# A change to a kernel

A Trainium2 kernel in raw Bass. Each change is traced through the code before it is run; then its result is given, and at the end why.

## The inputs

From the reference program:

~~~python
kernel_name = 'mk_gnn_preln_d1_gnn_r8_fca230'
_drawn_inputs = setup_inputs
def setup_inputs(seed: int=0):
    np.random.seed(seed)
    _w = jnp.asarray
    def _rec_inputs():
        import jax
        import jax.numpy as jnp
        _gk = jax.random.key(seed)
        x = -0.000202 + 1 * jax.random.normal(jax.random.fold_in(_gk, 1), (6250, 64), jnp.float32)
        _s = jax.random.randint(jax.random.fold_in(_gk, 2), (100000,), 0, 6250, jnp.int32)
        _d = jax.random.randint(jax.random.fold_in(_gk, 3), (100000,), 0, 6250, jnp.int32)
        _loop = jnp.arange(6250, dtype=jnp.int32)
        src = jnp.concatenate([_s, _d, _loop])
        dst = jnp.concatenate([_d, _s, _loop])
        _o = jnp.argsort(dst, stable=True)
        src = src[_o]
        dst = dst[_o]
        edge_attr_64 = -5.16925e-05 + 1.00005 * jax.random.normal(jax.random.fold_in(_gk, 11), (206250, 64), jnp.float32)
        return (x, src, dst, edge_attr_64)
    x, src, dst, edge_attr_64 = _rec_inputs()
    def _L0_gnn_setup():
        import jax, jax.numpy as jnp
        import numpy as np
        N_NODES = 12500
        N_EDGES = 200000
        D = 64
        key = jax.random.key(seed)
        ks = jax.random.split(key, 7)
        x = jax.random.normal(ks[0], (N_NODES, D), dtype=jnp.float32)
        edge_index = jax.random.randint(ks[1], (2, N_EDGES), 0, N_NODES, dtype=jnp.int64)
        edge_attr = jax.random.normal(ks[2], (N_EDGES, D), dtype=jnp.float32)
        s = 1.0 / np.sqrt(D)
        W1 = jax.random.normal(ks[3], (D, D), dtype=jnp.float32) * s
        b1 = jnp.zeros((D,), dtype=jnp.float32)
        W2 = jax.random.normal(ks[4], (D, D), dtype=jnp.float32) * s
        b2 = jnp.zeros((D,), dtype=jnp.float32)
        return {'x': x, 'edge_index': edge_index, 'edge_attr': edge_attr, 'W1': W1, 'b1': b1, 'W2': W2, 'b2': b2}
    _L0_gnn_all = _L0_gnn_setup()
    _L0_gnn_in = {k: v for k, v in _L0_gnn_all.items() if k in ('W1', 'b1', 'W2', 'b2')}
    del _L0_gnn_all
    return {'x': x, 'src': src, 'dst': dst, 'edge_attr_64': edge_attr_64, 'L0_gnn_W1': _L0_gnn_in['W1'], 'L0_gnn_b1': _L0_gnn_in['b1'], 'L0_gnn_W2': _L0_gnn_in['W2'], 'L0_gnn_b2': _L0_gnn_in['b2']}
def setup_inputs(seed=0):
    import zlib
    import numpy as np
    out = dict(_drawn_inputs(seed))
    spreads = {'L0_gnn_b1': (0.0, 0.8), 'L0_gnn_b2': (0.0, 0.8)}
    factors = {}
    for name, (base, spread) in spreads.items():
        noise = np.random.default_rng([zlib.crc32(name.encode()), seed]).standard_normal(out[name].shape)
        drawn = base * np.exp(spread * noise) if base else spread * noise
        out[name] = jnp.asarray(drawn.astype(out[name].dtype))
    for name, factor in factors.items():
        out[name] = (out[name] * factor).astype(out[name].dtype)
    return out
~~~

## The kernel

This version passes the check below. Parts that the changes do not touch are left out, as marked.

~~~python
from contextlib import ExitStack
import numpy as np
import concourse.bass as bass
from concourse import mybir
from concourse.alu_op_type import AluOpType as ALU
ACT = mybir.ActivationFunctionType
F32 = mybir.dt.float32
I32 = mybir.dt.int32
AX_X = mybir.AxisListType.X
P = 128
D = 64
EPS = 1e-5
N_NODES = 6250
N_EDGES = 206250
NODES_PER_PART = -(-N_NODES // P)
NODES_PAD = NODES_PER_PART * P
GROUP = 7
N_GROUPS = NODES_PER_PART // GROUP
assert N_GROUPS * GROUP == NODES_PER_PART
TILES_PER_CHUNK = 13
CHUNK = TILES_PER_CHUNK * P
N_CHUNKS = -(-N_EDGES // CHUNK)
EDGES_PAD = N_CHUNKS * CHUNK
SLOTS = 4
PAIR = 2
PAIRS = SLOTS // PAIR
TURNS = N_CHUNKS // SLOTS
assert TURNS * SLOTS == N_CHUNKS
MARGIN = 8
WIN = 64
AGG_COLS = MARGIN + NODES_PAD + WIN
BLOCK = 64
ENDS = 2
SEGMENT_STEPS = 3
N_BLOCKS = NODES_PAD // BLOCK
BANK = 512
TURN_ROWS = (4, GROUP - 4)
TURNS_BESIDE = ((0, 1, 2, 3), (4, 5), (6,), ())
FIRST_HALF = 4
NEAR_CHUNKS, FAR_CHUNKS = slice(0, 3 * SLOTS), slice(3 * SLOTS, N_CHUNKS)
PART = 192
FIRST_PART_TURN = 2
LOOP_PARTS = TURNS - FIRST_PART_TURN
LOOP_NODES = LOOP_PARTS * PART
LAST_NODES = 6048
END_PARTS = ((LOOP_NODES, LAST_NODES), (LAST_NODES, NODES_PAD))
END_COLS = NODES_PAD - LOOP_NODES
PENULT, LAST = LOOP_PARTS, LOOP_PARTS + 1
N_PARTS = LOOP_PARTS + len(END_PARTS)
LAST_CHUNK = -(-LAST_NODES * N_EDGES // (N_NODES * CHUNK)) + 1
assert LOOP_NODES < LAST_NODES and N_CHUNKS - SLOTS < LAST_CHUNK < N_CHUNKS
WEIGHT_LOADS = 6
PE_TILES = (4, 4, 4, 4)
PE_FIRST = (4, 4, 4, 4)
PE_MAX = max(PE_TILES)
PE_TURN = sum(PE_TILES)
CHUNKS_FREE = 2
CANDS_FREE = CHUNKS_FREE * PE_TILES[0]
assert PE_FIRST[-1] == PE_TILES[-1] and PE_MAX >= max(PE_FIRST)
CAND = GROUP
KEY_BLOCKS = N_GROUPS
DVE_BLOCKS = 2
KEYS_BEHIND = 1
POOL_LOW = 3
FIRST_NEAR = 1
NEAR_GROUPS = sum(len(g) for g in TURNS_BESIDE[:FIRST_NEAR + 1])
CAND_BANKS = 4
F16 = mybir.dt.float16
BF16 = mybir.dt.bfloat16
SCALE = 2048.0
assert D ** 0.5 * SCALE < 65504
ROUND = 1.5 * 2.0 ** 23
def pe_tiles(t, u):
    if isinstance(t, int):
        return PE_FIRST[u] if t == 0 else PE_TILES[u]
    return PE_TILES[u]
def pool_tiles(t, u):
    return TILES_PER_CHUNK - pe_tiles(t, u)
def pe_before(t, u, i=0):
    if isinstance(t, int):
        return sum(pe_tiles(c // SLOTS, c % SLOTS) for c in range(t * SLOTS + u)) + i
    return t * PE_TURN + (sum(PE_FIRST) - PE_TURN + sum(PE_TILES[:u]) + i)
def pool_through(t, u):
    if isinstance(t, int):
        return sum(pool_tiles(k, u) for k in range(t + 1))
    return t * pool_tiles(1, u) + pool_tiles(0, u)
def cand_bank(t, u, i):
    if isinstance(t, int) and t == 0:
        return (sum(PE_FIRST[:u]) + i + PE_TURN - sum(PE_FIRST)) % CAND_BANKS
    return (sum(PE_TILES[:u]) + i) % CAND_BANKS
def bank_uses_before(t, u, i):
    if isinstance(t, int):
        used = [pe_before(k // SLOTS, k % SLOTS, j) + 1 for k in range(t * SLOTS + u + 1)
                for j in range(pe_tiles(k // SLOTS, k % SLOTS))
                if (k < t * SLOTS + u or j < i) and cand_bank(k // SLOTS, k % SLOTS, j) == cand_bank(t, u, i)]
        return used[-1] if used else None
    place = sum(PE_TILES[:u]) + i
    same = [q for q in range(place) if q % CAND_BANKS == place % CAND_BANKS]
    if same:
        return pe_before(t, 0, same[-1] + 1)
    return pe_before(t, 0, [q for q in range(PE_TURN) if q % CAND_BANKS == place % CAND_BANKS][-1] + 1 - PE_TURN)
def build(nc, x_rows, x_t, src_t, src_keys, src_cands, dst_t, base_t, edges_t, w1, b1, w2, b2, out):
    h_table = nc.dram_tensor("h_table", [NODES_PAD, D], F32, kind="Internal").ap()
    h_store = h_table.rearrange("(a p b) d -> p a (b d)", a=N_GROUPS, p=P)
    key_table = nc.dram_tensor("key_table", [P, P * PE_MAX], F16, kind="Internal").ap()
    with ExitStack() as ctx:
        def sb(name, shape, dt=F32):
            return ctx.enter_context(nc.sbuf_tensor(name, shape, dt))
        def sem(name):
            return ctx.enter_context(nc.semaphore(name))
# ... lines 111 to 154 left out
        edge_pair = [sb(f"edge_pair{h}", [P, PAIR, TILES_PER_CHUNK, D]) for h in range(PAIRS)]
        idx = [idx_pair[u // PAIR][:, u % PAIR, :] for u in range(SLOTS)]
        edge = [edge_pair[u // PAIR][:, u % PAIR, :, :] for u in range(SLOTS)]
        gath = [sb(f"gath{u}", [P, TILES_PER_CHUNK, D]) for u in range(SLOTS)]
        parts = sb("parts", [P, ENDS, D, TILES_PER_CHUNK])
# ... lines 160 to 163 left out
        key_h = sb("key_h", [P, P * PE_MAX], F16)
        row_pick = sb("row_pick", [P, PAIR, P], F16)
        src_c = sb("src_c", [P, N_CHUNKS, PE_MAX], I32)
        cand_mask = sb("cand_mask", [P, N_CHUNKS * PE_MAX, CAND])
# ... lines 168 to 172 left out
        table_lo = sb("table_lo", [P, KEY_BLOCKS, D, CAND], F16)
        key_pair = [sb(f"key_pair{h}", [P, PAIR, P * PE_MAX], F16) for h in range(PAIRS)]
        key = [key_pair[u // PAIR][:, u % PAIR, :] for u in range(SLOTS)]
        keyhot = [sb(f"keyhot{i}", [P, KEY_BLOCKS, P * PE_MAX], F16) for i in range(2)]
        quot_k = [keyhot[0][:, 2 * i:2 * i + 2, :].rearrange("p a e -> p (a e)").bitcast(F32) for i in range(2)]
# ... lines 178 to 182 left out
        agg = sb("agg", [2 * D, AGG_COLS])
# ... lines 184 to 193 left out
        ps_edge = ctx.enter_context(nc.psum_tensor("ps_edge", [P, 2 * BANK], F32))
        ps = [ctx.enter_context(nc.psum_tensor(f"ps{i}", [P, BANK], F32)) for i in range(2)] + \
            [ps_edge[:, i * BANK:(i + 1) * BANK] for i in range(2)]
        edge_near = ps_edge[:, 0:TILES_PER_CHUNK * D].rearrange("p (r d) -> p r d", d=D)
        ps_cand = [ctx.enter_context(nc.psum_tensor(f"ps_cand{i}", [P, BANK], F32)) for i in range(CAND_BANKS)]
# ... lines 199 to 227 left out
        row_picked = sem("row_picked")
        masks_made = sem("masks_made")
        keys_spread = sem("keys_spread")
        table_hi_made = sem("table_hi_made")
        table_made = sem("table_made")
        key_loaded = [sem(f"key_loaded{h}") for h in range(PAIRS)]
        keyhot_ready = sem("keyhot_ready")
        cands_ready = sem("cands_ready")
        masked = sem("masked")
        selected = sem("selected")
        idx_loaded = [sem(f"idx_loaded{h}") for h in range(PAIRS)]
        edge_loaded = [sem(f"edge_loaded{h}") for h in range(PAIRS)]
        gathered = [sem(f"gathered{u}") for u in range(SLOTS)]
        slot_taken = sem("slot_taken")
        summed = sem("summed")
        edge_copied = sem("edge_copied")
        parted = sem("parted")
        ends_ready = sem("ends_ready")
        key_bias_made = sem("key_bias_made")
        key_distances = sem("key_distances")
        act_hots = sem("act_hots")
        onehot_ready = sem("onehot_ready")
        scattered = sem("scattered")
        accumulated = sem("accumulated")
        g_free = sem("g_free")
        g_idx_loaded = sem("g_idx_loaded")
        g_edge_loaded = sem("g_edge_loaded")
        g_gathered = sem("g_gathered")
        g_summed = sem("g_summed")
        g_msg = sem("g_msg")
        g_begun = sem("g_begun")
        g_onehot = sem("g_onehot")
        g_scattered = sem("g_scattered")
        g_step = sem("g_step")
        g_accumulated = sem("g_accumulated")
        layer1_done = sem("layer1_done")
        z1_ready = sem("z1_ready")
# ... lines 265 to 272 left out
        again_stored = sem("again_stored")
        def gather_rows(u, tiles, signal, released=None):
            for r in range(tiles):
                if released is not None and r in released:
                    nc.gpsimd.wait_ge(cands_ready, released[r])
                nc.gpsimd.indirect_dma_start(
                    out=gath[u][:, r, :], out_offset=None, in_=h_table,
                    in_offset=bass.IndirectOffsetOnAxis(ap=idx[u][:, r:r + 1], axis=0),
                ).then_inc(signal, 16)
        def first(t):
            return isinstance(t, int) and t == 0
        def back(t, u, n):
            turns = (n - u + SLOTS - 1) // SLOTS
            return t - turns, u - n + turns * SLOTS
        def near(t, u):
            return u > 0 or not first(t)
        def iota_grid(n):
            return iota_f[:, 0:n].unsqueeze(1).to_broadcast([P, TILES_PER_CHUNK, n])
        def alone(t, u):
            return isinstance(t, int) and (t, u) == (TURNS - 1, SLOTS - 1)
        def scatter_window(t, u):
            return ps[1][:, 0:WIN] if alone(t, u) else ps[0][:, u % PAIR * WIN:(u % PAIR + 1) * WIN]
        def scatter_ends(u, bank, signal):
            for k in range(ENDS):
                last = nc.tensor.matmul(bank[k * D:(k + 1) * D, :], ends[u][:, k, :], onehot[u][:, k, :],
                                        start=True, stop=True)
            last.then_inc(signal, 1)
        def scatter_strays(bank, signal):
            for r in range(TILES_PER_CHUNK):
                half = slice(r % 2 * D, r % 2 * D + D)
                last = nc.tensor.matmul(bank[half, 0:BLOCK], msg[:, r, :], stray_hot[:, r, :], start=(r < 2),
                                        stop=(r >= TILES_PER_CHUNK - 2))
            last.then_inc(signal, 1)
        def turn_bank(g, k):
            return g % 2 * len(TURN_ROWS) + k
        def centre(engine, g):
            return engine.tensor_tensor(x_a[:, group_rows(g), :], x_a[:, group_rows(g), :],
                                        row_mean[:, group_rows(g)].unsqueeze(2).to_broadcast([P, GROUP, D]),
                                        ALU.subtract)
        def group_rows(g):
            return slice(g * GROUP, (g + 1) * GROUP)
        def first_layer(nodes, n, out, done):
            nc.tensor.matmul(out, w1_sb[:, :], agg[:, bass.ds(nodes + MARGIN, n)], start=True,
                             stop=True).then_inc(done, 1)
        def first_relu(out, bank, ready):
            nc.scalar.activation(out, bank, ACT.Relu, bias=b1_sb[:, 0:1]).then_inc(ready, 1)
        def second_layer(z1, out, done):
            nc.tensor.matmul(out, w2_sb[:, :], z1, start=True, stop=True).then_inc(done, 1)
        def add_residual(out, x, bank, ready):
            nc.vector.scalar_tensor_tensor(out=out, in0=bank, scalar=b2_sb[:, 0:1], in1=x, op0=ALU.add,
                                           op1=ALU.add).then_inc(ready, 1)
        part_bank = [ps[1][0:D, k * PART:(k + 1) * PART] for k in range(2)]
        def end_cols(part):
            start, stop = END_PARTS[part - LOOP_PARTS]
            return slice(start - LOOP_NODES, stop - LOOP_NODES)
        def end_bank(part, layer):
            start, stop = END_PARTS[part - LOOP_PARTS]
            return ps_cand[2 * (part - LOOP_PARTS) + layer][0:D, 0:stop - start]
        def first_end_layer(part, done):
            first_layer(END_PARTS[part - LOOP_PARTS][0], END_PARTS[part - LOOP_PARTS][1] - END_PARTS[part - LOOP_PARTS][0],
                        end_bank(part, 0), done)
        block = ctx.enter_context(nc.Block())
        @block.sync
        def _(sp):
# ... lines 337 to 339 left out
            for h in range(PAIRS):
                sp.dma_start(idx_pair[h][:, :, :], src_t[:, h * PAIR:(h + 1) * PAIR, :]).then_inc(idx_loaded[h], 16)
            for h in range(PAIRS):
                sp.dma_start(edge_pair[h][:, :, :, :], edges_t[:, h * PAIR:(h + 1) * PAIR, :, :]
                             ).then_inc(edge_loaded[h], 16)
            for g in range(N_GROUPS):
                sp.wait_ge(h_ready, g + 1)
# ... lines 347 to 351 left out
            for h in range(1, PAIRS):
                sp.dma_start(key_pair[h][:, :, :].rearrange("p c e -> p (c e)"),
                             key_table[h * PAIR:(h + 1) * PAIR].rearrange("c e -> (c e)").partition_broadcast(P)
                             ).then_inc(key_loaded[h], 16)
            def load_pair(t, h):
                rows = bass.ds(t * SLOTS + h * PAIR, PAIR)
                end = (h + 1) * PAIR
                sp.wait_ge(keyhot_ready, t * SLOTS + (end - SLOTS))
                sp.wait_ge(act_hots, t * SLOTS + (end - SLOTS))
                sp.dma_start(key_pair[h][:, :, :].rearrange("p c e -> p (c e)"),
                             key_table[rows].rearrange("c e -> (c e)").partition_broadcast(P)
                             ).then_inc(key_loaded[h], 16)
                for u in range(h * PAIR, end):
                    sp.wait_ge(gathered[u], 16 * pool_through(t - 1, u) if isinstance(t, int) else
                               t * (16 * pool_tiles(1, u)) + 16 * (pool_tiles(0, u) - pool_tiles(1, u)))
                sp.dma_start(idx_pair[h][:, :, :], src_t[:, rows, :]).then_inc(idx_loaded[h], 16)
                sp.wait_ge(summed, t * SLOTS + end)
                sp.dma_start(edge_pair[h][:, :, :, :], edges_t[:, rows, :, :]).then_inc(edge_loaded[h], 16)
            sp.dma_start(b1_sb[:, :], b1).then_inc(weights_loaded, 16)
            for half in range(2):
# ... lines 372 to 388 left out
            def store_end(part, ready, count, stored):
                sp.wait_ge(ready, count)
                sp.dma_start(out[:, END_PARTS[part - LOOP_PARTS][0]:END_PARTS[part - LOOP_PARTS][1]],
                             end_out[:, end_cols(part)]).then_inc(stored, 16)
# ... lines 393 to 415 left out
        def _(pool):
            nc.gpsimd.iota(iota_i[:, :], [[1, P]], base=0, channel_multiplier=0).then_inc(iota_made, 1)
            nc.gpsimd.iota(iota_p[:, :], [[0, 1]], base=0, channel_multiplier=1).then_inc(iota_made, 1)
            nc.gpsimd.iota(key_iota_i[:, :], [[P, KEY_BLOCKS]], base=0, channel_multiplier=1).then_inc(iota_made, 1)
            part_ends = part_ends_i[:, :].rearrange("p (t u) -> p t u", u=SLOTS)
            nc.gpsimd.iota(part_ends[:, :, 0:1], [[PART, TURNS], [0, 1]], base=-PART, channel_multiplier=0
                           ).then_inc(part_ends_made, 1)
            nc.gpsimd.iota(part_ends[:, :, 1:SLOTS], [[PART, TURNS], [0, SLOTS - 1]], base=0, channel_multiplier=0
                           ).then_inc(part_ends_made, 1)
            for g in range(N_GROUPS):
                pool.wait_ge(mean_ready, g + 1)
                centre(nc.gpsimd, g).then_inc(centred, 1)
            pool.wait_ge(keys_loaded, 16)
            nc.gpsimd.tensor_scalar(quot_k[0], src_k[:, :], 1.0 / CAND, -(CAND // 2) / CAND, ALU.mult,
                                    ALU.add).then_inc(key_step, 1)
            pool.wait_ge(key_step, 1)
            nc.gpsimd.tensor_scalar(quot_k[1], quot_k[0], ROUND, None, ALU.add).then_inc(key_step, 1)
            pool.wait_ge(key_step, 2)
            nc.gpsimd.tensor_scalar(key_h[:, :], quot_k[1], -ROUND, None, ALU.add).then_inc(keys_made, 1)
            pool.wait_ge(h_stored, 16 * N_GROUPS)
            def gather_chunk(t, u):
                pool.wait_ge(idx_loaded[u // PAIR], t * 16 + 16)
                pool.wait_ge(summed, t * SLOTS + (u + 1))
                old_t, old_u = back(t, u, 2)
                n, m = pool_tiles(t, u), pe_tiles(old_t, old_u)
                gather_rows(u, n, gathered[u], {i * n // m: pe_before(old_t, old_u, i) + (1 + CANDS_FREE) for i in range(m)})
            pool.sem_inc(summed, SLOTS)
            pool.sem_inc(cands_ready, CANDS_FREE)
            for t in range(TURNS):
                for u in range(SLOTS):
                    gather_chunk(t, u)
            pool.wait_ge(flag_ready, 1)
            flag = pool.value_load(outside_i[0:1, 0:1], min_val=0, max_val=P)
            with pool.If(flag > 0):
                with pool.Fori(0, N_CHUNKS) as c:
                    pool.wait_ge(g_free, c + 1)
                    pool.wait_ge(g_idx_loaded, c * 16 + 16)
                    pool.sem_inc(slot_taken, 1)
                    gather_rows(0, TILES_PER_CHUNK, g_gathered)
        @block.scalar
        def _(act):
# ... lines 457 to 463 left out
            def mean(g):
                act.wait_ge(dve_sums, g + 1)
                nc.scalar.activation(row_mean[:, group_rows(g)], row_sum[:, group_rows(g)], ACT.Copy,
                                     scale=1.0 / D).then_inc(mean_ready, 1)
            def square(g):
                act.wait_ge(centred, g + 1)
                nc.scalar.activation(x_sq[:, group_rows(g), :], x_a[:, group_rows(g), :], ACT.Square
                                     ).then_inc(squared, 1)
            def deviation(groups):
                j = slice(groups[0] * GROUP, (groups[-1] + 1) * GROUP)
                act.wait_ge(summed_sq, groups[-1] + 1)
                nc.scalar.activation(row_std[:, j], row_ssq[:, j], ACT.Sqrt, bias=eps_col[:, 0:1],
                                     scale=1.0 / D).then_inc(std_ready, 1)
# ... lines 477 to 484 left out
            def spread_keys():
                for u in range(PAIR):
                    act.wait_ge(keys_spread, u + 1)
                    nc.scalar.activation(key[u], ps_cand[CAND_BANKS - 1 - u][:, 0:P * PE_MAX], ACT.Copy
                                         ).then_inc(key_loaded[0], 16 // PAIR)
            for g in range(N_GROUPS):
                act.wait_ge(h_ready, g + 1)
                nc.scalar.activation(table_hi[:, g, :, :], h_a[:, group_rows(g), :].rearrange("p b d -> p d b"),
                                     ACT.Copy, scale=SCALE).then_inc(table_hi_made, 1)
                if g == KEYS_BEHIND:
                    spread_keys()
            def zero_odd_half():
                act.wait_ge(ident_made, 1)
                nc.scalar.activation(agg[D:2 * D, :], iota_f[D:2 * D, 0:1].to_broadcast([D, AGG_COLS]), ACT.Copy,
                                     scale=0.0).then_inc(odd_half_zeroed, 1)
            agg_rows = agg[0:D, MARGIN:MARGIN + NODES_PAD].rearrange("d (a p b) -> d a b p", a=N_GROUPS, b=GROUP)
            def copy_turned(g):
                for k, n in enumerate(TURN_ROWS):
                    b = sum(TURN_ROWS[:k])
                    act.wait_ge(turned, g * len(TURN_ROWS) + k + 1)
                    nc.scalar.activation(agg_rows[:, g, b:b + n, :],
                                         ps[turn_bank(g, k)][0:D, 0:n * P].rearrange("d (b p) -> d b p", p=P),
                                         ACT.Copy).then_inc(turned_copied, 1)
            def copy_edges(t, u):
                act.wait_ge(edge_loaded[u // PAIR], t * 16 + 16)
                nc.scalar.activation(edge_near, edge[u], ACT.Copy).then_inc(edge_copied, 1)
            def compare_keys(t, u):
                n = pe_tiles(t, u) * P
                act.wait_ge(key_loaded[u // PAIR], t * 16 + 16)
                if u >= 2 or not first(t):
                    act.wait_ge(cands_ready, pe_before(*back(t, u, 1)) + CANDS_FREE)
                for a in range(DVE_BLOCKS, KEY_BLOCKS):
                    last = nc.scalar.activation(keyhot[u % 2][:, a, 0:n], key[u][:, P * PE_MAX - n:], ACT.Abs,
                                                bias=key_bias[:, a:a + 1])
                last.then_inc(key_distances, 1)
                act.wait_ge(key_distances, t * SLOTS + u)
                nc.scalar.activation(keyhot[u % 2][:, DVE_BLOCKS:, 0:n], keyhot[u % 2][:, DVE_BLOCKS:, 0:n], ACT.Relu,
                                     bias=hot_bias[:, 0:1], scale=-1.0 / SCALE).then_inc(act_hots, 1)
            def copy_next(t, u):
                act.wait_ge(parted, t * SLOTS + u)
                copy_edges(t, u)
            act.sem_inc(act_hots, 1)
            act.wait_ge(key_bias_made, 1)
            for u in range(SLOTS - 1):
# ... lines 529 to 542 left out
            for t in range(FIRST_PART_TURN, TURNS):
                for u in range(SLOTS):
# ... lines 545 to 547 left out
                    compare_keys(t, u)
                    copy_next(*back(t, u, 1))
            copy_next(TURNS - 1, SLOTS - 1)
            act.wait_ge(layer1_done, PENULT + 1)
# ... lines 552 to 566 left out
        def _(dve):
            steps = [0]
            def then(ins):
                steps[0] += 1
                ins.then_inc(dve_step, 1)
                dve.wait_ge(dve_step, steps[0])
# ... lines 573 to 576 left out
            nc.vector.tensor_copy(key_iota[:, :], key_iota_i[:, :])
            nc.vector.tensor_scalar(key_bias[:, :], key_iota_i[:, :], -1.0, None, ALU.mult).then_inc(key_bias_made, 1)
            nc.vector.tensor_copy(iota_pf[:, :], iota_p[:, :])
            then(nc.vector.tensor_copy(iota_f[:, :], iota_i[:, :]))
            nc.vector.tensor_scalar(ident[:, :], iota_f[:, :], iota_pf[:, 0:1], None,
                                    ALU.is_equal).then_inc(ident_made, 1)
            for u in range(PAIR):
                last = nc.vector.tensor_scalar(row_pick[:, u, :], iota_pf[:, 0:1].to_broadcast([P, P]), float(u), None,
                                               ALU.is_equal)
            last.then_inc(row_picked, 1)
            def quotient(out, steps_of, n):
                then(nc.vector.tensor_scalar(steps_of[0], n, 1.0 / CAND, -(CAND // 2) / CAND, ALU.mult, ALU.add))
                then(nc.vector.tensor_scalar(steps_of[1], steps_of[0], ROUND, None, ALU.add))
                return nc.vector.tensor_scalar(out, steps_of[1], -ROUND, None, ALU.add)
            def compare_keys(t, u):
                n = pe_tiles(t, u) * P
                dve.wait_ge(key_loaded[u // PAIR], t * 16 + 16)
                if u >= 2 or not first(t):
                    dve.wait_ge(cands_ready, pe_before(*back(t, u, 1)) + CANDS_FREE)
                for a in range(KEY_BLOCKS if first(t) and u == 0 else DVE_BLOCKS):
                    last = nc.vector.tensor_scalar(keyhot[u % 2][:, a, 0:n], key[u][:, P * PE_MAX - n:],
                                                   key_iota[:, a:a + 1], 1.0 / SCALE, ALU.is_equal, ALU.mult)
                last.then_inc(keyhot_ready, 1)
            for g in range(N_GROUPS):
                dve.wait_ge(x_loaded[g], 16)
                nc.vector.tensor_reduce(row_sum[:, group_rows(g)], x_a[:, group_rows(g), :], AX_X,
                                        ALU.add).then_inc(dve_sums, 1)
            def square_sums(g):
                dve.wait_ge(squared, g + 1)
                nc.vector.tensor_reduce(row_ssq[:, group_rows(g)], x_sq[:, group_rows(g), :], AX_X,
                                        ALU.add).then_inc(summed_sq, 1)
            def inverse(half, groups):
                j = slice(groups[0] * GROUP, (groups[-1] + 1) * GROUP)
                dve.wait_ge(std_ready, half + 1)
                then(nc.vector.reciprocal(row_rstd[:, j], row_std[:, j]))
            def scaled(g):
                nc.vector.scalar_tensor_tensor(
                    out=h_a[:, group_rows(g), :], in0=x_a[:, group_rows(g), :], scalar=0.0,
                    in1=row_rstd[:, group_rows(g)].unsqueeze(2).to_broadcast([P, GROUP, D]),
                    op0=ALU.max, op1=ALU.mult).then_inc(h_ready, 1)
# ... lines 617 to 635 left out
            def candidate_masks(t):
                n = SLOTS * PE_MAX
                return nc.vector.tensor_tensor(cand_mask[:, bass.ds(t * n, n), :],
                                               cand[:, bass.ds(t * SLOTS, SLOTS), :].rearrange("p c r -> p (c r)").unsqueeze(2)
                                               .to_broadcast([P, n, CAND]),
                                               iota_f[:, 0:CAND].unsqueeze(1).to_broadcast([P, n, CAND]),
                                               ALU.is_equal).then_inc(masks_made, 1)
            def candidate_numbers():
                then(nc.vector.tensor_copy(src_cf[:, :, :], src_c[:, :, :]))
                then(quotient(quot_c0[:, :, :], (quot_c0[:, :, :], quot_c1[:, :, :]), src_cf[:, :, :]))
                then(nc.vector.scalar_tensor_tensor(out=cand[:, :, :], in0=quot_c0[:, :, :], scalar=-float(CAND),
                                                    in1=src_cf[:, :, :], op0=ALU.mult, op1=ALU.add))
            def sides(chunks, k):
                r = k * (TILES_PER_CHUNK - 1)
                then(nc.vector.tensor_tensor(side[:, chunks, k, :], dst_i[:, chunks, :], dst_i[:, chunks, r:r + 1]
                                             .to_broadcast([P, chunks.stop - chunks.start, TILES_PER_CHUNK]),
                                             ALU.is_equal))
            def window_places(chunks):
                then(nc.vector.tensor_tensor(offset[:, chunks, :], dst_i[:, chunks, 0:TILES_PER_CHUNK:TILES_PER_CHUNK - 1],
                                             base_i[:, chunks].unsqueeze(2)
                                             .to_broadcast([P, chunks.stop - chunks.start, ENDS]), ALU.subtract))
                nc.vector.tensor_copy(place[:, chunks, 0], offset[:, chunks, 0])
                then(nc.vector.scalar_tensor_tensor(out=place[:, chunks, 1], in0=side[:, chunks, 0, TILES_PER_CHUNK - 1],
                                                    scalar=0.5, in1=offset[:, chunks, 1], op0=ALU.mult, op1=ALU.add))
            def covered_edges():
                then(nc.vector.tensor_tensor(stray[:, :, :], side[:, :, 0, :], side[:, :, 1, :], ALU.max))
            def least_covered():
                then(nc.vector.tensor_reduce(side_min[:, :], stray[:, :, :], mybir.AxisListType.XY, ALU.min))
            def outside_edges():
# ... lines 665 to 670 left out
                then(nc.vector.tensor_reduce(last_base[:, :], base_f[:, LAST_CHUNK:], AX_X, ALU.min))
                then(nc.vector.tensor_scalar(low[:, :], place_min[:, :], 0.0, None, ALU.is_lt))
                then(nc.vector.scalar_tensor_tensor(out=apart[:, :], in0=side_min[:, :], scalar=1.0,
                                                    in1=low[:, :], op0=ALU.is_lt, op1=ALU.max))
                then(nc.vector.scalar_tensor_tensor(out=outside_0[:, :], in0=place_max[:, :], scalar=float(WIN),
                                                    in1=apart[:, :], op0=ALU.is_ge, op1=ALU.max))
                then(nc.vector.scalar_tensor_tensor(out=outside_1[:, :], in0=least_room[:, :],
                                                    scalar=0.0, in1=outside_0[:, :],
                                                    op0=ALU.is_lt, op1=ALU.max))
                nc.vector.scalar_tensor_tensor(out=outside[:, :], in0=last_base[:, :],
                                               scalar=float(LAST_NODES + MARGIN), in1=outside_1[:, :],
                                               op0=ALU.is_lt, op1=ALU.max).then_inc(outside_ready, 1)
            def combine(t, u, between=None, ready=None):
                c = t * SLOTS + u
                if u > 0 or not first(t):
                    dve.wait_ge(selected, pe_before(t, u))
                dve.wait_ge(masks_made, t + 1)
                for i in range(pe_tiles(t, u)):
                    buf = cand_bank(t, u, i)
                    mask = cand_mask[:, bass.ds(c * PE_MAX + (PE_MAX - pe_tiles(t, u) + i), 1), :]
                    dve.wait_ge(cands_ready, pe_before(t, u, i) + (1 + CANDS_FREE))
                    nc.vector.tensor_tensor(picked[i][:, :, :],
                                            ps_cand[buf][:, 0:D * CAND].rearrange("p (d b) -> p d b", b=CAND),
                                            mask.to_broadcast([P, D, CAND]), ALU.mult).then_inc(masked, 1)
                    if ready is not None:
                        segment_step(i, *ready)
                    dve.wait_ge(masked, pe_before(t, u, i) + 1)
                    nc.vector.tensor_reduce(gath[u][:, pool_tiles(t, u) + i, :], picked[i][:, :, :], AX_X,
                                            ALU.add).then_inc(selected, 1)
                if between is not None:
                    dve.wait_ge(layer2_done, between - (FIRST_PART_TURN - 1))
                    dve.wait_ge(part_loaded, between * 16 - 16 * (FIRST_PART_TURN - 1))
                    add_residual(part_out[:, :], part_x[:, :], part_bank[1], out_ready)
                if ready is not None:
                    for step in range(pe_tiles(t, u), SEGMENT_STEPS):
                        segment_step(step, *ready)
                if u % 2 and not first(t):
                    dve.wait_ge(scattered, c - SLOTS + 1)
                nc.vector.tensor_tensor(onehot[u][:, :, :], iota_f[:, 0:WIN].unsqueeze(1).to_broadcast([P, ENDS, WIN]),
                                        place[:, bass.ds(c, 1), :].rearrange("p c k -> p (c k)").unsqueeze(2)
                                        .to_broadcast([P, ENDS, WIN]),
                                        ALU.is_equal).then_inc(onehot_ready, 1)
            def sum_edges(t, u):
                if near(t, u):
                    dve.wait_ge(edge_copied, t * SLOTS + u)
                else:
                    dve.wait_ge(edge_loaded[u // PAIR], t * 16 + 16)
                dve.wait_ge(gathered[u], 16 * pool_through(t, u) if isinstance(t, int) else
                            t * (16 * pool_tiles(1, u)) + 16 * pool_tiles(0, u))
                dve.wait_ge(selected, pe_before(t, u, pe_tiles(t, u)))
                if u > 0 or not first(t):
                    dve.wait_ge(parted, t * SLOTS + u)
                nc.vector.tensor_tensor(edge_near if near(t, u) else edge_sum, gath[u][:, :, :],
                                        edge_near if near(t, u) else edge[u], ALU.add).then_inc(summed, 1)
            def part_edges(t, u):
                dve.wait_ge(summed, t * SLOTS + (u + 1 + SLOTS))
                if u > 0 or not first(t):
                    dve.wait_ge(ends_ready, t * SLOTS + u)
                for k in range(ENDS):
                    last = nc.vector.scalar_tensor_tensor(
                        out=parts[:, k, :, :], in0=(edge_near if near(t, u) else edge_sum).rearrange("p r d -> p d r"),
                        scalar=0.0,
                        in1=side[:, bass.ds(t * SLOTS + u, 1), k, :].rearrange("p c r -> p (c r)").unsqueeze(1)
                        .to_broadcast([P, D, TILES_PER_CHUNK]), op0=ALU.max, op1=ALU.mult)
                last.then_inc(parted, 1)
            def add_parts(t, u):
                dve.wait_ge(parted, t * SLOTS + u + 1)
                nc.vector.tensor_reduce(ends[u][:, :, :], parts[:, :, :, :], AX_X, ALU.add).then_inc(ends_ready, 1)
            def segment_step(step, t, u):
                if step == 0:
                    sum_edges(t, u)
                elif step == 1:
                    part_edges(t, u)
                elif step == 2:
                    add_parts(t, u)
            def window_base(t, u):
                return dve.value_load(base_i[0:1, bass.ds(t * SLOTS + u, 1)], min_val=0, max_val=N_NODES - 1)
            def accumulate(t, u, base=None, scattered_through=0):
                if base is None:
                    base = window_base(t, u)
                dve.wait_ge(scattered, t * SLOTS + (u + 1 + scattered_through))
                dve.wait_ge(accumulated, t * SLOTS + u + 1)
                window = bass.ds(base + MARGIN, WIN)
                nc.vector.tensor_tensor(agg[:, window], agg[:, window],
                                        scatter_window(t, u), ALU.add).then_inc(accumulated, 1)
            def chunk(t, u, since=2, between=None, late=(6, 5)):
                if since > 0:
                    compare_keys(t, u)
                if u == 0:
                    candidate_masks(t)
                if u % 2:
                    for n in late:
                        accumulate(*back(t, u, n), scattered_through=n - late[-1])
                if since >= 1:
                    combine(*back(t, u, 1), between, back(t, u, 2) if since >= 2 else None)
            dve.wait_ge(meta_loaded, 16 * 3)
            candidate_numbers()
            candidate_masks(0)
            for k in range(ENDS):
                sides(NEAR_CHUNKS, k)
            window_places(NEAR_CHUNKS)
            compare_keys(0, 1)
            combine(0, 0)
            chunk(0, 2, late=())
            chunk(0, 3, late=())
            dve.wait_ge(odd_half_zeroed, 1)
            nc.vector.memset(agg[0:D, 0:MARGIN], 0.0)
            dve.wait_ge(turned_copied, N_GROUPS * len(TURN_ROWS))
            nc.vector.memset(agg[0:D, MARGIN + NODES_PAD:], 0.0).then_inc(accumulated, 1)
            for u in range(SLOTS):
                chunk(1, u, late=(5,) if u == 1 else (6, 5))
                if u < ENDS:
                    sides(FAR_CHUNKS, u)
# ... lines 784 to 791 left out
            for t in range(FIRST_PART_TURN, TURNS):
                for u in range(SLOTS):
                    chunk(t, u, between=t if u == SLOTS - 1 else None)
            combine(TURNS - 1, SLOTS - 1, None, (TURNS - 1, SLOTS - 2))
            accumulate(TURNS - 2, SLOTS - 1, base_before, 1)
            accumulate(TURNS - 1, 0, bases[0])
            for step in range(SEGMENT_STEPS):
                if step == SEGMENT_STEPS - 1:
                    dve.wait_ge(outside_counted, 1)
                    nc.vector.tensor_copy(outside_i[0:1, 0:1], ps_cand[3][0:1, BANK - 1:BANK]).then_inc(flag_ready, 1)
                segment_step(step, TURNS - 1, SLOTS - 1)
            accumulate(TURNS - 1, 1, bases[1], 1)
            accumulate(TURNS - 1, 2, bases[2])
            accumulate(TURNS - 1, 3, bases[3])
            dve.wait_ge(accumulated, 1 + N_CHUNKS)
            dve.wait_ge(layer2_done, PENULT + 1)
            add_residual(end_out[:, end_cols(PENULT)], end_x[:, end_cols(PENULT)], end_bank(PENULT, 1), out_ready)
            dve.wait_ge(flag_ready, 1)
            flag = dve.value_load(outside_i[0:1, 0:1], min_val=0, max_val=P)
            with dve.If(flag > 0):
                dve.wait_ge(out_stored, 16 * LAST)
                nc.vector.tensor_scalar(offset[:, :, :], place[:, :, :], 0.0, None, ALU.is_ge).then_inc(g_step, 1)
                dve.wait_ge(g_step, 1)
                nc.vector.scalar_tensor_tensor(out=offset[:, :, :], in0=place[:, :, :], scalar=float(WIN),
# ... lines 816 to 829 left out
                with dve.Fori(0, N_CHUNKS) as c:
# ... lines 831 to 838 left out
                    with dve.Fori(0, N_BLOCKS) as b:
                        done = c * N_BLOCKS + b
                        dve.wait_ge(g_step, done + c + 8)
                        nc.vector.tensor_tensor(stray_hot, iota_grid(BLOCK),
                                                stray_rel[:, :].unsqueeze(2).to_broadcast([P, TILES_PER_CHUNK, BLOCK]),
                                                ALU.is_equal).then_inc(g_onehot, 1)
                        dve.wait_ge(g_onehot, done + 1)
                        nc.vector.tensor_scalar(stray_rel[:, :], stray_rel[:, :], -float(BLOCK), None,
                                                ALU.add).then_inc(g_step, 1)
                        dve.wait_ge(g_scattered, done + 1)
# ... lines 849 to 860 left out
        def _(pe):
            def turn_h(g):
                pe.wait_ge(ident_made, 1)
                pe.wait_ge(h_ready, g + 1)
                for k, n in enumerate(TURN_ROWS):
                    if g >= 2:
                        pe.wait_ge(turned_copied, (g - 2) * len(TURN_ROWS) + k + 1)
                    for i in range(n):
                        last = nc.tensor.transpose(ps[turn_bank(g, k)][0:D, i * P:(i + 1) * P],
                                                   h_a[:, g * GROUP + sum(TURN_ROWS[:k]) + i, :], ident[:, :])
                    last.then_inc(turned, 1)
            def first_candidates():
                pe.wait_ge(keyhot_ready, 1)
                for a in range(KEY_BLOCKS):
                    pe.wait_ge(table_made, a + 1)
                    for i in range(pe_tiles(0, 0)):
                        for half in (table_hi, table_lo):
                            last = nc.tensor.matmul(ps_cand[cand_bank(0, 0, i)][:, 0:D * CAND],
# ... lines 879 to 884 left out
            def candidates(t, u):
                c = t * SLOTS + u
                pe.wait_ge(keyhot_ready, c + 1)
                pe.wait_ge(act_hots, c + 1)
                for i in range(pe_tiles(t, u)):
                    bank = ps_cand[cand_bank(t, u, i)]
                    uses = bank_uses_before(t, u, i)
                    if uses is not None:
                        pe.wait_ge(masked, uses)
                    for a in range(KEY_BLOCKS):
                        for half in (table_hi, table_lo):
                            last = nc.tensor.matmul(bank[:, 0:D * CAND], keyhot[u % 2][:, a, i * P:(i + 1) * P],
                                                    half[:, a, :, :].rearrange("p d b -> p (d b)"),
                                                    start=(a == 0 and half is table_hi),
                                                    stop=(a == KEY_BLOCKS - 1 and half is table_lo))
                    last.then_inc(cands_ready, 1)
            def scatter_chunk(t, u):
                c = t * SLOTS + u
                pe.wait_ge(onehot_ready, c + 1)
                if u % PAIR and not alone(t, u):
                    pe.wait_ge(accumulated, c + 1)
                pe.wait_ge(ends_ready, c + 1)
                scatter_ends(u, scatter_window(t, u), scattered)
            for g in TURNS_BESIDE[0][:2]:
                turn_h(g)
            pe.wait_ge(row_picked, 1)
            pe.wait_ge(keys_made, 1)
            for u in range(PAIR):
                nc.tensor.matmul(ps_cand[CAND_BANKS - 1 - u][:, 0:P * PE_MAX], row_pick[:, u, :], key_h[:, :],
                                 start=True, stop=True).then_inc(keys_spread, 1)
            first_candidates()
            for g in TURNS_BESIDE[0][2:]:
                turn_h(g)
            for u in range(1, SLOTS):
# ... lines 919 to 923 left out
            def pair(t, u, layer):
                candidates(t, u)
                if layer and u >= PAIR:
                    pe.wait_ge(z1_ready, t - (FIRST_PART_TURN - 1))
                    second_layer(part_z1[:, :], part_bank[1], layer2_done)
                candidates(t, u + 1)
                scatter_chunk(*back(t, u, 3))
                scatter_chunk(*back(t, u, 2))
                if layer and u < PAIR:
                    first_layer(t * PART - FIRST_PART_TURN * PART, PART, part_bank[0], layer1_done)
            for u in range(0, SLOTS, PAIR):
                pair(1, u, False)
            pe.wait_ge(weights_loaded, 16 * WEIGHT_LOADS)
            for t in range(FIRST_PART_TURN, TURNS):
                for u in range(0, SLOTS, PAIR):
                    pair(t, u, True)
            scatter_chunk(TURNS - 1, 1)
            scatter_chunk(TURNS - 1, 2)
            pe.wait_ge(outside_ready, 1)
            pe.wait_ge(masked, pe_before(TURNS, 0))
            nc.tensor.matmul(ps_cand[3][0:1, BANK - 1:BANK], outside[:, :], ones_col[:, :], start=True,
                             stop=True).then_inc(outside_counted, 1)
            pe.wait_ge(accumulated, 1 + LAST_CHUNK)
            first_end_layer(PENULT, layer1_done)
            pe.wait_ge(out_ready, LOOP_PARTS)
# ... lines 949 to 952 left out
            flag = pe.value_load(outside_i[0:1, 0:1], min_val=0, max_val=P)
            pe.wait_ge(accumulated, 1 + N_CHUNKS)
            with pe.If(flag > 0):
                with pe.Fori(0, N_CHUNKS) as c:
# ... lines 957 to 975 left out
def kernel(x, src, dst, edge_attr_64, L0_gnn_W1, L0_gnn_b1, L0_gnn_W2, L0_gnn_b2):
# ... lines 977 to 1005 left out
    args = [nc.dram_tensor(name, a.shape, mybir.dt.from_np(a.dtype), kind="ExternalInput").ap()
            for name, a in arrays.items()]
    args.append(nc.dram_tensor("out", [D, NODES_PAD], F32, kind="ExternalOutput").ap())
# ... lines 1009 to 1012 left out
~~~

## The check

Each version is built for the chip and then run in the instruction-level simulator with its race detector on. The run must end, and the outputs must be finite and agree with the reference within bounds. A version can fail by a data race, a semaphore race, a deadlock, NaN or inf, wrong values, a read of memory that it has not written, or a refusal by the build. The simulator fills memory that was never written with NaN and refuses most reads of bytes that still belong to an earlier tile.

## Change 1, to the kernel above

~~~diff
--- before.py
+++ after.py
@@ -246,7 +246,6 @@
         key_bias_made = sem("key_bias_made")
         key_distances = sem("key_distances")
         act_hots = sem("act_hots")
-        onehot_ready = sem("onehot_ready")
         scattered = sem("scattered")
         accumulated = sem("accumulated")
         g_free = sem("g_free")
@@ -434,7 +433,8 @@
             nc.gpsimd.tensor_scalar(key_h[:, :], quot_k[1], -ROUND, None, ALU.add).then_inc(keys_made, 1)
             pool.wait_ge(h_stored, 16 * N_GROUPS)
             def gather_chunk(t, u):
-                pool.wait_ge(idx_loaded[u // PAIR], t * 16 + 16)
+                if u % PAIR == 0:
+                    pool.wait_ge(idx_loaded[u // PAIR], t * 16 + 16)
                 pool.wait_ge(summed, t * SLOTS + (u + 1))
                 old_t, old_u = back(t, u, 2)
                 n, m = pool_tiles(t, u), pe_tiles(old_t, old_u)
@@ -506,11 +506,13 @@
                                          ps[turn_bank(g, k)][0:D, 0:n * P].rearrange("d (b p) -> d b p", p=P),
                                          ACT.Copy).then_inc(turned_copied, 1)
             def copy_edges(t, u):
-                act.wait_ge(edge_loaded[u // PAIR], t * 16 + 16)
+                if u % PAIR == 0 or first(t):
+                    act.wait_ge(edge_loaded[u // PAIR], t * 16 + 16)
                 nc.scalar.activation(edge_near, edge[u], ACT.Copy).then_inc(edge_copied, 1)
             def compare_keys(t, u):
                 n = pe_tiles(t, u) * P
-                act.wait_ge(key_loaded[u // PAIR], t * 16 + 16)
+                if u % PAIR == 0 or first(t):
+                    act.wait_ge(key_loaded[u // PAIR], t * 16 + 16)
                 if u >= 2 or not first(t):
                     act.wait_ge(cands_ready, pe_before(*back(t, u, 1)) + CANDS_FREE)
                 for a in range(DVE_BLOCKS, KEY_BLOCKS):
@@ -590,7 +592,8 @@
                 return nc.vector.tensor_scalar(out, steps_of[1], -ROUND, None, ALU.add)
             def compare_keys(t, u):
                 n = pe_tiles(t, u) * P
-                dve.wait_ge(key_loaded[u // PAIR], t * 16 + 16)
+                if u % PAIR == 0:
+                    dve.wait_ge(key_loaded[u // PAIR], t * 16 + 16)
                 if u >= 2 or not first(t):
                     dve.wait_ge(cands_ready, pe_before(*back(t, u, 1)) + CANDS_FREE)
                 for a in range(KEY_BLOCKS if first(t) and u == 0 else DVE_BLOCKS):
@@ -684,7 +687,8 @@
                 c = t * SLOTS + u
                 if u > 0 or not first(t):
                     dve.wait_ge(selected, pe_before(t, u))
-                dve.wait_ge(masks_made, t + 1)
+                if u == 0:
+                    dve.wait_ge(masks_made, t + 1)
                 for i in range(pe_tiles(t, u)):
                     buf = cand_bank(t, u, i)
                     mask = cand_mask[:, bass.ds(c * PE_MAX + (PE_MAX - pe_tiles(t, u) + i), 1), :]
@@ -709,7 +713,7 @@
                 nc.vector.tensor_tensor(onehot[u][:, :, :], iota_f[:, 0:WIN].unsqueeze(1).to_broadcast([P, ENDS, WIN]),
                                         place[:, bass.ds(c, 1), :].rearrange("p c k -> p (c k)").unsqueeze(2)
                                         .to_broadcast([P, ENDS, WIN]),
-                                        ALU.is_equal).then_inc(onehot_ready, 1)
+                                        ALU.is_equal)
             def sum_edges(t, u):
                 if near(t, u):
                     dve.wait_ge(edge_copied, t * SLOTS + u)
@@ -717,15 +721,12 @@
                     dve.wait_ge(edge_loaded[u // PAIR], t * 16 + 16)
                 dve.wait_ge(gathered[u], 16 * pool_through(t, u) if isinstance(t, int) else
                             t * (16 * pool_tiles(1, u)) + 16 * pool_tiles(0, u))
-                dve.wait_ge(selected, pe_before(t, u, pe_tiles(t, u)))
-                if u > 0 or not first(t):
-                    dve.wait_ge(parted, t * SLOTS + u)
+                if alone(t, u):
+                    dve.wait_ge(selected, pe_before(t, u, pe_tiles(t, u)))
                 nc.vector.tensor_tensor(edge_near if near(t, u) else edge_sum, gath[u][:, :, :],
                                         edge_near if near(t, u) else edge[u], ALU.add).then_inc(summed, 1)
             def part_edges(t, u):
                 dve.wait_ge(summed, t * SLOTS + (u + 1 + SLOTS))
-                if u > 0 or not first(t):
-                    dve.wait_ge(ends_ready, t * SLOTS + u)
                 for k in range(ENDS):
                     last = nc.vector.scalar_tensor_tensor(
                         out=parts[:, k, :, :], in0=(edge_near if near(t, u) else edge_sum).rearrange("p r d -> p d r"),
@@ -745,11 +746,12 @@
                     add_parts(t, u)
             def window_base(t, u):
                 return dve.value_load(base_i[0:1, bass.ds(t * SLOTS + u, 1)], min_val=0, max_val=N_NODES - 1)
-            def accumulate(t, u, base=None, scattered_through=0):
+            def accumulate(t, u, base=None, scattered_through=0, behind=False):
                 if base is None:
                     base = window_base(t, u)
                 dve.wait_ge(scattered, t * SLOTS + (u + 1 + scattered_through))
-                dve.wait_ge(accumulated, t * SLOTS + u + 1)
+                if u % PAIR or not behind:
+                    dve.wait_ge(accumulated, t * SLOTS + u + 1)
                 window = bass.ds(base + MARGIN, WIN)
                 nc.vector.tensor_tensor(agg[:, window], agg[:, window],
                                         scatter_window(t, u), ALU.add).then_inc(accumulated, 1)
@@ -760,7 +762,7 @@
                     candidate_masks(t)
                 if u % 2:
                     for n in late:
-                        accumulate(*back(t, u, n), scattered_through=n - late[-1])
+                        accumulate(*back(t, u, n), scattered_through=n - late[-1], behind=True)
                 if since >= 1:
                     combine(*back(t, u, 1), between, back(t, u, 2) if since >= 2 else None)
             dve.wait_ge(meta_loaded, 16 * 3)
@@ -900,7 +902,6 @@
                     last.then_inc(cands_ready, 1)
             def scatter_chunk(t, u):
                 c = t * SLOTS + u
-                pe.wait_ge(onehot_ready, c + 1)
                 if u % PAIR and not alone(t, u):
                     pe.wait_ge(accumulated, c + 1)
                 pe.wait_ge(ends_ready, c + 1)
~~~

### Trace

1. The hunks in order, without judgement.
 - The semaphore `onehot_ready` is deleted.
 - Pool `gather_chunk` waits on `idx_loaded[h]` only for even u.
 - Scalar `copy_edges` waits on `edge_loaded[h]` only for even u or t=0.
 - Scalar `compare_keys` does the same with `key_loaded[h]`.
 - Vector `compare_keys` waits on `key_loaded[h]` only for even u.
 - `combine` waits on `masks_made` only for u=0.
 - The `onehot[u]` write loses its increment.
 - `sum_edges` waits on `selected` only when `alone`, and loses its `parted` wait (buffers `gath`, `edge_near`, `edge_sum`).
 - `part_edges` loses its `ends_ready` wait (buffer `parts`).
 - `accumulate` gains `behind`, and an even u with `behind=True` skips the `accumulated` wait (buffer `agg`). `chunk` passes `behind=True`.
 - `scatter_chunk` loses its `onehot_ready` wait.

2. Constants: CHUNK=1664, N_CHUNKS=ceil(206250/1664)=124, TURNS=31, PE tiles 4 per chunk, pool tiles 9. `pe_before(t,u)` = 16t+4u. `accumulated` is 1 after the memset, and j+2 after the accumulate of chunk j.

3. Pair loads. Does u=1 or u=3 reach data whose load was not awaited?
 - Pool runs u=0,1,2,3 in program order. `idx_pair[0]` comes in one DMA, and u=0 waits for t*16+16, the full count that the Trainium skill's DMA page requires. u=1 is issued later from the same queue.
 - The Scalar copies run in the order c=1,2,3,... At t=0 the near copies begin at u=1, which `first(t)` still makes wait. For t>=1, u=0 waits before u=1.
 - The Scalar key compare also begins at (0,1), since `act.sem_inc(act_hots, 1)` stands in for (0,0). The same exception covers it.
 - Vector `compare_keys(0,1)` now has no wait of its own. The (0,0) call lies in lines left out, but the branch `KEY_BLOCKS if first(t) and u == 0` and the wait `keyhot_ready, 1` presuppose it. That call waits for 16, which is two increments of 8 from `spread_keys`. u=2 waits on `key_loaded[1]` before u=3.
 These reads stay covered.

4. Masks. `candidate_masks(0)` gives 1 before `combine(0,0)`, which waits for 1. `chunk(1,0)` makes mask 1 and then runs `combine(0,3)`. `combine(1,0)` in `chunk(1,1)` waits for 2, and (1,1) to (1,3) follow it on the same engine. At t=30 the wait is for 31. All four chunks of a turn read what that one instruction wrote, so one wait serves.

5. `onehot`. Can PE read `onehot[u]` before it is written? `combine(c)` ends with the write. `add_parts(c)`, which increments `ends_ready` to c+1, is issued in `combine(c+1)`, or after `combine(30,3)` for chunk 123. Before it, `part_edges(c)` waits on `summed` from `sum_edges(c)`, itself queued after the onehot write. The skill calls the Vector queue strict FIFO, and passing lines such as `last.then_inc(parted, 1)` let one increment cover two writes. `pe.wait_ge(ends_ready, c + 1)` closes this.

6. `selected` in `sum_edges`. For c=5, `sum_edges(1,1)` runs inside `combine(1,2)`, which opened with `selected >= pe_before(1,2)=24`. The removed wait asked for pe_before(1,1,4)=24, the same number. Chunk 123 has no following combine and keeps its wait through `alone`. No `gath` row is read early.

7. `parted` in `sum_edges`. The hazard is overwriting `edge_near` while `part_edges(c-1)` reads it. `sum_edges` waits for `edge_copied >= c`, and the Scalar copy that gives that count first waits for `parted >= c` in `copy_next`. For c=1 the previous chunk used `edge_sum`, so the two buffers differ. The handoff through the Scalar engine holds the order.

8. `ends_ready` in `part_edges`. The hazard is overwriting `parts` while `add_parts(c-1)` reads it. `add_parts(c-1)` runs at i=2 of `combine(c)`; the reduces of i=2 and i=3 follow it. `combine(c+1)` starts with a wait for all the selections of `combine(c)`, so that reader is finished. For chunk 123, `sum_edges` waits for `selected` = 496, again behind `add_parts(122)`. Covered.

9. `accumulate`. Which calls lose the wait? `chunk` accumulates only for odd u, with `late=(6, 5)`.
 - c=5 uses `late=(5,)` and calls accumulate(0). The skipped wait was for 1, from the memset. `chunk(1,0)` and its `combine(0,3)` lie between, and the `selected` wait opening `combine` in later chunks comes after this call. However, `combine(0,3)` itself has `wait_ge(masked, ...)` on instructions queued behind the memset, so the memset is finished.
 - c=7 calls accumulate(1), then accumulate(2).
 - c=9 calls accumulate(3), then accumulate(4).
 - c=123 calls accumulate(117), then accumulate(118).
 The odd chunk always comes first and the even one directly after it.

10. Trip c=7 in full. accumulate(1) has u=1, so it waits for `scattered` >= 3 (`scattered_through` = 1) and `accumulated` >= 2. It then reads and writes `agg[:, window]` and increments `accumulated` to 3 on completion. accumulate(2) has u=2 and `behind` true: `if u % PAIR or not behind` is false. It waits for `scattered` >= 3, which the previous call has already passed, and issues its own read and write of `agg`.

11. Do the windows meet? There are 206250/6250 = 33 edges per node, so a chunk spans about 50 nodes while WIN=64. The bases of chunks 1 and 2 are near 50 and 101, giving windows of about [50,114) and [101,165), offset by the same MARGIN. About 13 columns written by the first are read by the second. How `kernel` makes `base_t` is left out, but `place` must lie in [0,64) around sorted `dst`, so neighbouring windows overlap.

12. Does anything else order the two?
 - `window_base` is a `value_load` of `base_i`. It touches neither `agg` nor a semaphore raised by accumulate(1).
 - The PE's `accumulated` wait stands before the odd scatter of chunk 1 and asks for accumulate(0), not accumulate(1). Scatter(2) has no such wait.
 - No other Vector instruction or satisfied-late wait stands between them.
 The Vector page of the Trainium skill states that the DRAIN does not make a same-engine read after write safe: the tail that the previous op just wrote is read stale. The overlap here is exactly the tail of the first window. FIFO completion order does not order a read against the write directly ahead of it.

13. The odd call kept its wait, although its predecessor lies two chunks back behind many waits and PE's own `accumulated` wait. The even call needed the wait and lost it. The final calls after the loops pass no `behind` and keep theirs.

14. Weighing. Steps 3 to 9 close. Steps 10 to 12 leave a read after write on `agg` with nothing ordering it, first at chunk 2 and again at each pair in the loops. All waits can still be met, so no hang is expected. The race detector should stop the run at accumulate(2) against accumulate(1) before any value is compared. The forecast is a data race on `agg`.

Verdict before the run: it fails with a data race (chance of passing: 5 in 100).

### Result

The version failed with a data race.

~~~text
RaceCondition: Single-core race (core 0)
READ(agg) without proper synchronization with prior op WRITE(agg) which is DVE instruction #156, but this READ is only synchronized with DVE instructions through #153.
Prior Instruction I-6735 : DVE TensorTensor out=[dt.float32@agg_set:R[DVE_tmp_6740][[6344, 128], [1, 64]]] in=[dt.float32@agg_set:R[DVE_tmp_6740][[6344, 128], [1, 64]], dt.float32@ps0_set+64:[[512, 128], [1, 64]]] op=AluOpType.add  update:S[accumulated]++1
Current Instruction I-6752 : DVE TensorTensor out=[dt.float32@agg_set:R[DVE_tmp_6757][[6344, 128], [1, 64]]] in=[dt.float32@agg_set:R[DVE_tmp_6757][[6344, 128], [1, 64]], dt.float32@ps0_set:[[512, 128], [1, 64]]] op=AluOpType.add  update:S[accumulated]++1
~~~

## Trying a fix

Step 12 found it. The `WRITE(agg)` at #156, I-6735, reads `ps0_set+64`, as odd chunk 1 does; I-6752 reads `ps0_set`, as chunk 2 does, synchronized only through #153. The repair must supply `accumulated` before the even call; the odd call is already ordered by `scattered`.

~~~diff
--- before.py
+++ after.py
@@ -751,5 +751,5 @@
                     base = window_base(t, u)
                 dve.wait_ge(scattered, t * SLOTS + (u + 1 + scattered_through))
-                if u % PAIR or not behind:
+                if u % PAIR == 0 or not behind:
                     dve.wait_ge(accumulated, t * SLOTS + u + 1)
                 window = bass.ds(base + MARGIN, WIN)
~~~

Every even call now waits for the odd write directly ahead: chunk 2 waits for 3. Odd calls in `chunk` lose theirs, but PE waits for `accumulated` c+1 before odd scatter c, and `accumulate` waits for that scatter; chunk 1 thus follows accumulate(0). No count changes. The new risk is this path through PE, together with any fault in another hunk that the first race hid; both look small. Chance of passing: 90 in 100.

The patched version passed the check.

The pass confirms that the wait before the even calls was missing, in the simulator alone, as the patched version was not run on a chip. It cures the fault. It gives up the dropped even wait and drops the odd one instead; no run tested that drop, or any other hunk, alone. The forecast's "Every even call now waits for the odd write directly ahead" is false for accumulate(0) at c=5, which waits for the memset's count.

## Why change 1 failed

The rule, in the race message and on the Vector engine page of the Trainium skill, is that a same-engine read after write on the Vector queue is not safe without proper synchronization. Before the change, the unconditional `dve.wait_ge(accumulated, t * SLOTS + u + 1)` gave it. That page measured stale tails on bf16 copies. Where windows overlap, a stale read on a chip could lose sums (not run).

The trace in hindsight. The forecast was right, by the true cause. Steps 10 and 12 decided it, and both hold.

Step 9's "The odd chunk always comes first" is false. At c=5, `late=(5,)` issues accumulate(0) with no odd call before it, as that step's own list shows.

Step 11 rests on the left-out `base_t`; its bases near 50 and 101 are an estimate, and so is the 13-column overlap. Steps 3 and 7 lean on partly left-out Scalar and Vector lines.

Step 13 names PE's own `accumulated` wait but does not conclude from it that the odd call's own wait is redundant. The patched version keeps the change's other removals, so its pass agrees with steps 3 to 8 under the simulator.

To carry over. When a wait between in-place updates on one Vector queue is made conditional, pair each call with the one issued directly before it. Where the two may touch the same bytes, drop the wait only if another awaited semaphore already implies the earlier completion, as the odd scatter does here, or an explicit drain stands between the two.
